# A change to a kernel

A Trainium2 kernel in raw Bass. Each change is traced through the code before it is run; then its result is given, and at the end why.

## The inputs

The reference program's inputs, by name, type and shape:

~~~text
x: float32 [32, 256, 256]
ctx_512: float32 [32, 77, 128]
L0_attn_W_theta: float32 [64, 256]
L0_attn_W_phi: float32 [64, 256]
L0_attn_W_g: float32 [256, 256]
L0_xattn_Wq: float32 [256, 1024]
L0_xattn_Wk: float32 [128, 1024]
L0_xattn_Wv: float32 [128, 1024]
L0_xattn_Wo: float32 [1024, 256]
L0_xattn_bo: float32 [256]
L0_ffn_router_indices: int32 [512, 2]
L0_ffn_routing_weights: float32 [512, 8]
L0_ffn_gate_up_proj: float32 [8, 256, 512]
L0_ffn_gate_up_proj_bias: float32 [8, 512]
L0_ffn_down_proj: float32 [8, 256, 256]
L0_ffn_down_proj_bias: float32 [8, 256]
L1_attn_Wq: float32 [256, 256]
L1_attn_Wk: float32 [256, 256]
L1_attn_Wv: float32 [256, 256]
L1_attn_Wg: float32 [256, 256]
L1_attn_Wgt: float32 [256, 16]
L1_attn_Wo: float32 [256, 256]
L1_xattn_Wq: float32 [256, 256]
L1_xattn_bq: float32 [256]
L1_xattn_Wk: float32 [128, 256]
L1_xattn_bk: float32 [256]
L1_xattn_Wv: float32 [128, 256]
L1_xattn_bv: float32 [256]
L1_ffn_gate_weight: float32 [8, 256]
L1_ffn_ln_gamma: float32 [256]
L1_ffn_ln_beta: float32 [256]
L1_ffn_wi: float32 [8, 256, 1024]
L1_ffn_wo: float32 [8, 1024, 256]
L1_ffn_conf_w1: float32 [128, 256]
L1_ffn_conf_b1: float32 [128]
L1_ffn_conf_w2: float32 [1, 128]
L1_ffn_conf_b2: float32 [1]
L1_ffn_comp_w: float32 [1, 256]
L1_ffn_comp_b: float32 [1]
~~~

## The kernel

This version passes the check below. Parts that the changes do not touch are left out, as marked.

~~~python
from contextlib import ExitStack
import concourse.bass as bass
from concourse import mybir
ALU = mybir.AluOpType
ACT = mybir.ActivationFunctionType
AX = mybir.AxisListType
F32 = mybir.dt.float32
BF16 = mybir.dt.bfloat16
I32 = mybir.dt.int32
P = 128
B, T, D = 32, 256, 256
NT = T // P
KD = D // P
LATENT = 64
def linear_attention(nc, res, ident, x_in, wthT, wphT, wgT, prefetch, router):
    L2 = 2 * LATENT
    NP = B // 2
    with ExitStack() as ctx:
        def sb(name, shape, dt=F32):
            return ctx.enter_context(nc.sbuf_tensor("A_" + name, shape, dt))
        def psum(name, shape):
            return ctx.enter_context(nc.psum_tensor("A_" + name, shape, F32))
        def sem(name):
            return ctx.enter_context(nc.semaphore("A_" + name))
# ... lines 25 to 27 left out
        xT = sb("xT", [P, 2, KD, T])
# ... lines 29 to 39 left out
        weights, x_loaded, xn_ready, xT_done, xT_ready, tp_done, tp_ready = map(
            sem, "weights x_loaded xn_ready xT_done xT_ready tp_done tp_ready".split())
        tT_done, tT_ready, uT_done, uT_ready, u_done, u_ready, v_done, v_ready, out_done, out_added = map(
# ... lines 43 to 57 left out
        def _(pool):
            def copy_x(p, i, first):
                if not first:
                    pool.wait_ge(uT_done, p - 1)
                for c in range(2):
                    nc.gpsimd.tensor_copy(xn[:, i, c], res[:, p * 2 + c]).then_inc(xn_ready, 1)
# ... lines 64 to 72 left out
        def _(pe):
            def transpose_x(p, i):
                for c in range(2):
                    pe.wait_ge(xn_ready, p * 2 + (c + 1))
                    for k in range(KD):
                        for t in range(NT):
                            last = nc.tensor.transpose(ps_xT[:, c, k, t * P:(t + 1) * P], xn[:, i, c, t, k * P:(k + 1) * P], ident[:])
                    last.then_inc(xT_done, 1)
# ... lines 81 to 105 left out
            def v_mm(p):
# ... lines 107 to 109 left out
                last.then_inc(v_done, 1)
            def out_mm(p, i):
                pe.wait_ge(v_ready, p + 1)
                pe.wait_ge(out_added, p)
                for t in range(NT):
                    for c in range(2):
                        rows = slice(c * LATENT, (c + 1) * LATENT)
# ... lines 117 to 145 left out
        def _(act):
            def copy_x(p):
                for c in range(2):
                    act.wait_ge(xT_done, p * 2 + (c + 1))
                    nc.scalar.activation(xT[:, c], ps_xT[:, c], ACT.Copy).then_inc(xT_ready, 1)
            def copy_theta(p, i):
                act.wait_ge(tT_done, p + 1)
                nc.scalar.activation(thetaT[:, i], ps_ut[:, D:D + T], ACT.Copy).then_inc(tT_ready, 1)
            def copy_uT(p):
                act.wait_ge(uT_done, p + 1)
                nc.scalar.activation(uT[:], ps_uT[:, 0:D], ACT.Copy).then_inc(uT_ready, 1)
            def copy_u(p):
                act.wait_ge(u_done, p + 1)
                nc.scalar.activation(u[:].rearrange("p k l -> p (k l)"), ps_ut[:, 0:KD * L2], ACT.Copy).then_inc(u_ready, 1)
            def copy_v(p):
                act.wait_ge(v_done, p + 1)
                nc.scalar.activation(v[:], ps_v[:, 0:D], ACT.Copy, scale=D ** -0.5).then_inc(v_ready, 1)
# ... lines 163 to 176 left out
            copy_v(NP - 1)
        @block.vector
        def _(dve):
# ... lines 180 to 183 left out
                dve.wait_ge(out_done, p + 1)
                for c in range(2):
                    last = nc.vector.tensor_tensor(res[:, p * 2 + c], res[:, p * 2 + c], ps_out[:, c], ALU.add)
                last.then_inc(out_added, 1)
            dve.wait_ge(numbers, 1)
            router.convert(nc)
            copy_tp(0)
            copy_tp(1)
            with dve.Fori(0, NP - 2) as p:
                add_out(p)
                copy_tp(p + 2)
# ... lines 195 to 205 stand in the diff
    sp.dma_start(w["bo"][:], i["L0_xattn_bo"].rearrange("(a n) -> a n", a=1).partition_broadcast(P)).then_inc(w_loaded, 16)
def cross_attention(nc, res, ident, half, eps, ctxT, ctx_loaded, w, w_loaded):
    H, HD, S = 16, 64, ctxT.shape[2]
    INNER = H * HD
    MT = INNER // P
    Q = 4
    HQ = H // Q
    KB = 3
# ... lines 214 to 237 stand in the diff
        rsum = sb("rsum", [P, U, 2 * HQ])
        rinv = sb("rinv", [P, U, 2 * HQ])
        pT = sb("pT", [P, KB, HQ, T])
        oT = sb("oT", [P, MT, T])
        ps_s = [psum(f"ps_s{i}", [P, 2, 512]) for i in range(2)]
        ps_m = psum("ps_m", [P, 4, 512])
        def sem(name):
# ... lines 245 to 257 stand in the diff
            def norm_scale(b):
                pool.wait_ge(aggr, b + 1)
                nc.gpsimd.tensor_tensor(veps[:], mv[:, :, 1], eps[:], ALU.add).then_inc(var_eps, 1)
                pool.wait_ge(var_eps, b + 1)
                nc.gpsimd.tensor_tensor(rstd[:], veps[:], half[:], ALU.pow).then_inc(rstd_ready, 1)
            def keep_residual(b):
                pool.wait_ge(xn_ready, b + 1)
                for t in range(NT):
                    last = nc.gpsimd.tensor_tensor(res[:, b, t], xn[:, t], bo[:], ALU.add)
                last.then_inc(resid_ready, 1)
            def stage_keys(j, b, first=False):
                if not first:
                    pool.wait_ge(k_done, j * 3)
                    pool.sem_inc(seen)
                nc.gpsimd.tensor_copy(ctx_k[:], ctxT[:, b:b + 2] if first else ctxT[:, bass.ds(b, 2)]).then_inc(ctxk_ready, 1)
            def stage_values(b, first=False):
                if not first:
                    pool.wait_ge(v_done, b * 2)
                    pool.sem_inc(seen)
                nc.gpsimd.tensor_copy(ctx_v[:, 0:S], ctxT[:, b]).then_inc(ctxv_ready, 1)
# ... lines 278 to 282 left out
            nc.gpsimd.memset(prob[:], 0.0).then_inc(pads_ready, 1)
            pool.wait_ge(w_loaded, 80)
# ... lines 285 to 294 left out
        def _(pe):
            def transpose_x(b, bank):
                pe.wait_ge(xn_ready, b + 1)
                for k in range(KD):
                    for t in range(NT):
                        last = nc.tensor.transpose(ps_m[:, bank, k * T + t * P:k * T + (t + 1) * P],
                                                   xn[:, t, k * P:(k + 1) * P], ident[:])
                last.then_inc(xT_done, 1)
            def project_k(g, bank):
                for i, m in enumerate(GROUPS[g]):
# ... lines 305 to 318 stand in the diff
                                          wv[:].rearrange("p (r q n) -> p q r n", r=2, q=Q)[:, q], start=True, stop=True)
                if last:
                    mm.then_inc(v_done, 1)
            def project_values(b, bank0, bank1, free0, free1):
                pe.wait_ge(ctxv_ready, b + 1)
                free0()
                project_v(0, bank0, 0, False)
                project_v(1, bank0, HQ * HD, True)
# ... lines 327 to 339 stand in the diff
                pe.wait_ge(v_ready, b * 2 + 2)
                for r in range(2):
                    for kb in range(KB):
                        for q in range(Q):
                            rows = slice(q * G, (q + 1) * G)
                            for c in range(2):
                                last = nc.tensor.matmul(ps_m[c * HD:(c + 1) * HD, q, r * T:(r + 1) * T], v[rows, par, kb, 2 * r + c],
                                                        pT[rows, kb, 2 * r + c], start=kb == 0, stop=kb == KB - 1)
                last.then_inc(av_done, 1)
            def project_out(b, t, bank):
                pe.wait_ge(oT_ready, b * 2 + 2)
                for m in range(MT):
# ... lines 352 to 423 stand in the diff
                project_k(g, g)
# ... lines 425 to 448 stand in the diff
        def _(act):
            def exponential(b, u):
                p = prob[:, u % 2].rearrange("p g h k -> p (g h) k")[:, :, 0:S]
                act.wait_ge(sub_ready, b * U + u + 1)
                nc.scalar.activation(p, p, ACT.Exp, scale=HD ** -0.5).then_inc(exp_ready, 1)
            def copy_k(j, g, bank):
                ms = GROUPS[g]
# ... lines 456 to 473 stand in the diff
                act.wait_ge(v_done, b * 2 + 2)
                nc.scalar.activation(v[:, par, 2].rearrange("p h d -> p (h d)"), ps_m[:, bank1, 0:HQ * HD], ACT.Copy)\
                    .then_inc(v_ready, 1)
            def copy_oT(b):
# ... lines 478 to 529 stand in the diff
            def norm_stats(b):
                for t in range(NT):
                    last = nc.vector.bn_stats(st[:, t], res[:, b, t])
                last.then_inc(stats, 1)
                dve.wait_ge(stats, b + 1)
                dve.sem_inc(stats_seen)
                for t in range(NT):
                    last = nc.vector.bn_aggr(mv[:, t], st[:, t])
                last.then_inc(aggr, 1)
            def norm_apply(b):
                dve.wait_ge(rstd_ready, b + 1)
                dve.wait_ge(xT_done, b)
# ... lines 542 to 546 left out
            def shift(b, u):
                sc = ps_s[u % 2][:, :, 0:HQ * S].rearrange("p g (h k) -> p g h k", k=S)
                m = mx[:, u % 2].rearrange("p (g h) -> p g h", g=2)
                dve.wait_ge(s_done, b * U + u + 1)
                nc.vector.tensor_reduce(m, sc, AX.X, ALU.max).then_inc(max_ready, 1)
                dve.wait_ge(max_ready, b * U + u + 1)
                nc.vector.tensor_tensor(prob[:, u % 2, :, :, 0:S], sc, m.unsqueeze(3).to_broadcast([P, 2, HQ, S]),
                                        ALU.subtract).then_inc(sub_ready, 1)
            def normalise(b, u, first=False):
                p = prob[:, u % 2].rearrange("p g h k -> p (g h) k")[:, :, 0:S]
                dve.wait_ge(exp_ready, b * U + u + 1)
                nc.vector.tensor_reduce(rsum[:, u], p, AX.X, ALU.add).then_inc(sum_ready, 1)
                dve.wait_ge(sum_ready, b * U + u + 1)
                nc.vector.reciprocal(rinv[:, u], rsum[:, u]).then_inc(inv_ready, 1)
                dve.wait_ge(inv_ready, b * U + u + 1)
                nc.vector.tensor_tensor(p, p, rinv[:, u].unsqueeze(2).to_broadcast([P, 2 * HQ, S]), ALU.mult).then_inc(prob_ready, 1)
                dve.wait_ge(prob_ready, b * U + u + 1)
                if not first:
                    dve.wait_ge(av_done, b)
                for g in range(2):
                    tok = slice((2 * u + g) * G, (2 * u + g + 1) * G)
                    last = nc.vector.transpose(pT[:, :, :, tok].rearrange("p a h j -> p h a j"),
                                               prob[:, u % 2, g].rearrange("p h (a j) -> p h a j", j=G))
                last.then_inc(pT_ready, 1)
# ... lines 571 to 616 stand in the diff
            for t in range(NT):
                add_out(B - 1, t)
def expert_ffn(nc, res, ident, half, idx_d, rw_d, wgu_d, bgu_d, wdn_d, bdn_d, prefetch):
    E, NTOK = wgu_d.shape[0], idx_d.shape[0]
    TI = NTOK // P
    NB = NTOK // T
    with ExitStack() as ctx:
        def sb(name, shape, dt=F32):
            return ctx.enter_context(nc.sbuf_tensor("C_" + name, shape, dt))
        def psum(name, shape):
            return ctx.enter_context(nc.psum_tensor("C_" + name, shape, F32))
# ... lines 628 to 644 left out
        xT = sb("xT", [P, KD, NTOK])
# ... lines 646 to 651 left out
        def sem(name):
            return ctx.enter_context(nc.semaphore("C_" + name))
        in_loaded, gu_loaded0, gu_loaded1, dn_loaded0, dn_loaded1, step, stats, aggr, var_eps, rstd_ready, xn_ready = map(
            sem, "in_loaded gu_loaded0 gu_loaded1 dn_loaded0 dn_loaded1 step stats aggr var_eps rstd_ready xn_ready".split())
        xT_done, xT_ready, coef_ready, cT_done, cT_ready, bias_done, acc_init = map(
            sem, "xT_done xT_ready coef_ready cT_done cT_ready bias_done acc_init".split())
        h_done, h_read, sig_ready, inter_step, inter_ready, d_done, d_read = map(
            sem, "h_done h_read sig_ready inter_step inter_ready d_done d_read".split())
# ... lines 660 to 701 left out
        def _(pe):
# ... lines 703 to 706 left out
            last.then_inc(xT_done, 1)
# ... lines 708 to 820 left out
RET_H, RET_D = 16, 16
RET_U = 4
# ... lines 823 to 833 left out
def retention_weights(nc, ctx):
    shapes = {"wqk": [P, KD, 2 * D], "wvg": [P, KD, 2 * D], "wgt": [P, KD, RET_H], "wo": [P, KD, D], "upto": [P, P],
              "after": [P, P], "head_mask": [P, 2], "block_mask": [P, P], "sel": [P, RET_H, P], "nsel": [P, RET_H, P]}
    w = {k: ctx.enter_context(nc.sbuf_tensor("D_" + k, shape, BF16 if k in ("sel", "nsel") else F32)) for k, shape in shapes.items()}
    return w, ctx.enter_context(nc.semaphore("D_w_loaded"))
# ... lines 839 to 843 left out
def gated_retention(nc, res, ident, half, eps, w, w_loaded, prefetch):
    H, HD, U = RET_H, RET_D, RET_U
    HT = H // 2
    with ExitStack() as ctx:
        def sb(name, shape, dt=F32):
            return ctx.enter_context(nc.sbuf_tensor("D_" + name, shape, dt))
        def psum(name, shape):
            return ctx.enter_context(nc.psum_tensor("D_" + name, shape, F32))
        wqk, wvg, wgt, wo, upto, after, head_mask, block_mask, sel, nsel = (w[k] for k in (
# ... lines 853 to 869 left out
        xT = sb("xT", [P, KD, T])
# ... lines 871 to 889 left out
        kT = sb("kT", [P, NT, 2, P])
# ... lines 891 to 907 left out
        ps_s = psum("ps_s", [P, 2, 512])
# ... lines 909 to 912 left out
        def sem(name):
            return ctx.enter_context(nc.semaphore("D_" + name))
        set_ready, stats, seen, aggr, var_eps, rstd_ready, xn_ready, resid_ready = map(
            sem, "set_ready stats seen aggr var_eps rstd_ready xn_ready resid_ready".split())
        xT_done, qk_done, vg_done, z_done, bc_done, bcT_done, qkT_done, qdT_done = map(
            sem, "xT_done qk_done vg_done z_done bc_done bcT_done qkT_done qdT_done".split())
        e_done, s_done, st_done, av_done, o_done, yT_done, w_done = map(
            sem, "e_done s_done st_done av_done o_done yT_done w_done".split())
        xT_ready, qk_raw, vg_raw, ssq_ready, ze_ready, zl_ready, dec_ready, qkT_ready, qdT_ready = map(
            sem, "xT_ready qk_raw vg_raw ssq_ready ze_ready zl_ready dec_ready qkT_ready qdT_ready".split())
        exp_ready, oT_ready, osq_ready, o_ready, eg_ready, yT_ready, norm_step = map(
            sem, "exp_ready oT_ready osq_ready o_ready eg_ready yT_ready norm_step".split())
        z_step, z_ready, ld_ready, f_step, f_ready, qk_ready, v_ready, att_raw, state_ready, oss_ready = map(
            sem, "z_step z_ready ld_ready f_step f_ready qk_ready v_ready att_raw state_ready oss_ready".split())
        y_step, y_ready, sg_ready, res_ready = map(sem, "y_step y_ready sg_ready res_ready".split())
# ... lines 928 to 1018 left out
        def _(pe):
            def transpose_x(b):
                pe.wait_ge(xn_ready, b + 1)
                for k in range(KD):
                    for t in range(NT):
                        last = nc.tensor.transpose(ps_f[0][:, k * T + t * P:k * T + (t + 1) * P],
                                                   xn[:, t, k * P:(k + 1) * P], ident[:])
                last.then_inc(xT_done, 1)
# ... lines 1027 to 1064 left out
            def products(b, n):
                c, r = n // 2, n % 2
                for bank in range(2):
                    rows = slice(32 * (2 * r + bank), 32 * (2 * r + bank) + 32)
# ... lines 1069 to 1072 left out
            def values(b, n):
                c, r = n // 2, n % 2
                pe.wait_ge(att_ready, b * U + n + 1)
                for e in range(2):
                    for hf in range(2):
                        for bank in range(2):
                            pair = hf * 4 + 2 * r + bank
                            rows = slice(32 * (2 * hf + bank), 32 * (2 * hf + bank) + 32)
# ... lines 1081 to 1110 left out
            def project_out(b):
                pe.wait_ge(yT_ready, b + 1)
                for t in range(NT):
                    for k in range(KD):
                        last = nc.tensor.matmul(ps_f[0][:, t * D:(t + 1) * D], yT[:, k, t * P:(t + 1) * P], wo[:, k],
                                                start=k == 0, stop=k == KD - 1)
                last.then_inc(w_done, 1)
# ... lines 1118 to 1206 left out
        def _(act):
            def exponential(b, n):
                act.wait_ge(e_done, b * U + n + 1)
                nc.scalar.activation(dexp[:, n % 2], ps_e[:].rearrange("p a n -> p (a n)"), ACT.Exp).then_inc(exp_ready, 1)
            def copy_x(b):
                act.wait_ge(xT_done, b + 1)
                nc.scalar.activation(xT[:].rearrange("p k t -> p (k t)"), ps_f[0][:], ACT.Copy).then_inc(xT_ready, 1)
# ... lines 1214 to 1244 left out
            def copy_oT(b):
                act.wait_ge(av_done, b * U + U)
                nc.scalar.activation(oT[:], ps_oT[:], ACT.Copy).then_inc(oT_ready, 1)
# ... lines 1248 to 1313 left out
        def _(dve):
            def norm_stats(b):
# ... lines 1316 to 1442 left out
    shapes = {"bq": [P, KD], "bk": [P, KD], "bvc": [P, KD], "wqT": [P, KD, D], "wk": [P, D], "wv": [P, D + EXPERTS],
              "wvT": [P, KD, P], "bv": [S, D + EXPERTS]}
# ... lines 1445 to 1455 left out
    S = w["bv"].shape[0]
    sp.dma_start(w["bv"][:, 0:D], i["L1_xattn_bv"].rearrange("(a n) -> a n", a=1).partition_broadcast(S)).then_inc(w_loaded, 16)
def cross_attention_and_tokens(nc, res, ident, ones, ctxT, w, w_loaded, logits, tok_scale, gate_bias, gammaT, betaT, gateT, x5_d, fin_late, x5_late, out_late, out):
    S = ctxT.shape[2]
# ... lines 1460 to 1462 left out
    with ExitStack() as ctx:
        def sb(name, shape, dt=F32):
            return ctx.enter_context(nc.sbuf_tensor("E_" + name, shape, dt))
        def psum(name, shape):
            return ctx.enter_context(nc.psum_tensor("E_" + name, shape, F32))
        def sem(name):
            return ctx.enter_context(nc.semaphore("E_" + name))
        wqT, wk, wv, wvT, bq, bk, bvc, bv = (w[k] for k in ("wqT", "wk", "wv", "wvT", "bq", "bk", "bvc", "bv"))
# ... lines 1471 to 1489 left out
        xT = sb("xT", [P, KD, T])
        ctx_cur = sb("ctx_cur", [P, S])
        kT = sb("kT", [P, KD, S])
# ... lines 1493 to 1495 left out
        prob = sb("prob", [P, NT, S])
        rsum = sb("rsum", [P, NT])
        rinv = sb("rinv", [P, NT])
        pT = sb("pT", [S, NT, P])
# ... lines 1500 to 1504 left out
        ps_s = psum("ps_s", [P, 512])
# ... lines 1506 to 1512 left out
        xT_done, k_done, kq_done, v_done, s_done, pT_done, o_done = map(
# ... lines 1514 to 1516 left out
        xT_ready, k_ready, kq_ready, v_ready, max_ready, exp_ready, pT_ready, inv_ready, res_ready = map(
# ... lines 1518 to 1593 left out
        def _(pe):
            def transpose_x(b):
                pe.wait_ge(xn_ready, b + 1)
                for k in range(KD):
                    for t in range(NT):
                        last = nc.tensor.transpose(ps_x[:, k, t * P:(t + 1) * P], xn[:, t, k * P:(k + 1) * P], ident[:])
                last.then_inc(xT_done, 1)
            def project_k(b):
                pe.wait_ge(ctx_ready, b + 1)
                for m in range(KD):
                    last = nc.tensor.matmul(k_out[:, m], wk[:, m * P:(m + 1) * P], ctx_cur[:], start=True, stop=True)
                last.then_inc(k_done, 1)
# ... lines 1606 to 1611 left out
            def project_v(b):
                pe.wait_ge(v_ready, b)
                nc.tensor.matmul(ps_v[0:S, 0:D + E], ctx_cur[:], wv[:], start=True, stop=True).then_inc(v_done, 1)
            def scores(b):
# ... lines 1616 to 1630 left out
            def values(b):
                pe.wait_ge(pT_ready, b + 1)
                pe.wait_ge(v_ready, b + 1)
                pe.wait_ge(res_ready, b * NT)
                for t in range(NT):
                    last = nc.tensor.matmul(ps_o[:, t, 0:D + E], pT[:, t], v[:], start=True, stop=True)
                last.then_inc(o_done, 1)
# ... lines 1638 to 1672 left out
        def _(act):
            def copy_x(b):
                act.wait_ge(xT_done, b + 1)
                nc.scalar.activation(xT[:], ps_x[:], ACT.Copy).then_inc(xT_ready, 1)
            def copy_k(b):
                act.wait_ge(k_done, b + 1)
                for m in range(KD):
                    last = nc.scalar.activation(kT[:, m], k_out[:, m], ACT.Identity, bias=bk[:, m:m + 1])
                last.then_inc(k_ready, 1)
# ... lines 1682 to 1684 left out
            def exponential(b):
                act.wait_ge(max_ready, b + 1)
                for t in range(NT):
                    nc.scalar.activation(prob[:, t], s_out[:, t, 0:S], ACT.Exp, bias=nmx[:, t:t + 1],
                                         accum_out=rsum[:, t:t + 1]).then_inc(exp_ready, 1)
# ... lines 1690 to 1719 left out
        def _(dve):
            def norm_stats(first, last_of):
                for i, b in enumerate((first, last_of)):
                    if b is not None:
                        for t in range(NT):
                            last = nc.vector.bn_stats(st[:, i, t], res[:, b, t])
                last.then_inc(stats, 1)
# ... lines 1727 to 1746 left out
            def copy_v(b):
                dve.wait_ge(v_done, b + 1)
                nc.vector.tensor_tensor(v[:], ps_v[0:S, 0:D + E], bv[:], ALU.add).then_inc(v_ready, 1)
# ... lines 1750 to 1814 left out
        def sb(name, shape, dt=F32):
            return ctx.enter_context(nc.sbuf_tensor("R_" + name, shape, dt))
# ... lines 1817 to 1838 left out
def route(nc, ones, logits, tok_scale, gate_bias, before, table, capacity, xg, router, prefetch):
# ... lines 1840 to 1843 left out
    with ExitStack() as ctx:
        def sb(name, shape, dt=F32):
            return ctx.enter_context(nc.sbuf_tensor("G_" + name, shape, dt))
        def sem(name):
            return ctx.enter_context(nc.semaphore("G_" + name))
# ... lines 1849 to 1852 left out
        first = sb("first", [P, NTILE])
# ... lines 1854 to 1857 left out
        prob = sb("prob", [P, NTILE])
# ... lines 1859 to 1969 left out
def moe_ffn(nc, ident, half, gammaT, betaT, table, x5_d, xg, wi, wo, w_in, wi_d, wo_d, out, x5_late, out_late, capacity):
    E, _, I = wi_d.shape
    NTOK = x5_d.shape[0]
    TI, MI = capacity // P, I // P
    EPS = 1e-5
    rows = out.rearrange("b t d -> (b t) d")
    with ExitStack() as ctx:
        def sb(name, shape, dt=F32):
            return ctx.enter_context(nc.sbuf_tensor("H_" + name, shape, dt))
        def psum(name, shape):
            return ctx.enter_context(nc.psum_tensor("H_" + name, shape, F32))
        def sem(name):
            return ctx.enter_context(nc.semaphore("H_" + name))
# ... lines 1983 to 1997 left out
        stats, seen, aggr, var_eps, rstd_ready, ng_ready, xT_done, tok_ready, h_done, h_ready, d_done, sum_ready, fin_ready = map(
# ... lines 1999 to 2043 left out
            def body(e, u, more, more2):
                if more:
                    norm_scale(e * 2 + 1, EPS)
                norm_scale(e * 2 + 2 if more else E * 2 - 1, EPS / 4)
                keep_slots(e, u)
                if more2:
                    gather(e + 2, u, None)
                scatter(e)
# ... lines 2052 to 2064 left out
            def transpose(e):
                pe.wait_ge(ng_ready, e + 1)
                for k in range(KD):
                    for t in range(TI):
                        last = nc.tensor.transpose(ps_x[k][:, t * P:(t + 1) * P], ng[:, t, k * P:(k + 1) * P], ident[:])
                last.then_inc(xT_done, 1)
# ... lines 2071 to 2112 left out
            def body(e, more):
                for m in range(MI):
                    act.wait_ge(h_done, e * MI + m + 1)
                    nc.scalar.activation(hT[:, m], ps_h[m % 2][:], ACT.Gelu).then_inc(h_ready, 1)
                if more:
                    tokens(e + 1)
# ... lines 2119 to 2169 left out
def program(nc, i, out):
    with ExitStack() as ctx:
# ... lines 2172 to 2176 left out
        NTOK, E = B * T, i["L1_ffn_wi"].shape[0]
        router = RouterNumbers(nc, ctx, NTOK // P, E, CAPACITY)
        ctxT = ctx.enter_context(nc.sbuf_tensor("ctxT", [P, B, i["ctxT"].shape[2]], F32))
# ... lines 2180 to 2190 left out
        with ExitStack() as cross:
            w, w_loaded = cross_attention_weights(nc, cross, i["L0_xattn_Wk"].shape[1])
# ... lines 2193 to 2197 left out
        before = ctx.enter_context(nc.sbuf_tensor("before", [P, P], F32))
# ... lines 2199 to 2207 left out
        with ExitStack() as single:
# ... lines 2209 to 2218 left out
            with ExitStack() as retention:
                w, w_loaded = retention_weights(nc, retention)
                expert_ffn(nc, res, ident, half, i["L0_ffn_router_indices"], i["L0_ffn_routing_weights"], i["L0_ffn_gate_up"],
                           i["L0_ffn_gate_up_bias"], i["L0_ffn_down_proj"], i["L0_ffn_down_proj_bias"],
                           lambda sp: load_retention_weights(sp, w, w_loaded, i))
                gated_retention(nc, res, ident, half, eps, w, w_loaded, prefetch_single)
# ... lines 2225 to 2229 left out
        I = wi_d.shape[2]
        xg = ctx.enter_context(nc.sbuf_tensor("xg", [P, 2, CAPACITY // P, D], F32))
        wi = ctx.enter_context(nc.sbuf_tensor("wi", [P, 2, KD, I], F32))
        wo = ctx.enter_context(nc.sbuf_tensor("wo", [P, 2, I // P, D], F32))
        w_in = [ctx.enter_context(nc.semaphore(f"w_in{u}")) for u in range(2)]
        def prefetch_experts(sp):
            for e in range(2):
                load_experts(sp, wi, wo, w_in, wi_d, wo_d, e, e)
        route(nc, ones, logits, tok_scale, gate_bias, before, table, CAPACITY, xg, router, prefetch_experts)
        moe_ffn(nc, ident, half, gammaT, betaT, table, x5_d, xg, wi, wo, w_in, wi_d, wo_d, out, x5_late, out_late, CAPACITY)
CAPACITY = 512
def kernel(**inputs):
    import ml_dtypes
    import numpy as np
    import concourse.bacc as bacc
# ... lines 2245 to 2253 stand in the diff
        arrays[k] = given[k]
    w, bias = given["L0_ffn_gate_up_proj"], given["L0_ffn_gate_up_proj_bias"]
    arrays["L0_ffn_gate_up"] = np.concatenate([w[..., ::2], w[..., 1::2]], -1)
    arrays["L0_ffn_gate_up_bias"] = np.concatenate([bias[:, ::2], bias[:, 1::2]], -1).reshape(len(bias), -1, P).transpose(2, 0, 1)
    for k in ("L1_xattn_bq", "L1_xattn_Wk", "L1_xattn_bk", "L1_xattn_Wv", "L1_xattn_bv", "L1_ffn_ln_gamma", "L1_ffn_ln_beta",
              "L1_ffn_wi", "L1_ffn_wo"):
        arrays[k] = given[k]
    arrays["L1_xattn_WvT"] = given["L1_xattn_Wv"].T
    arrays["L1_xattn_WqT"], arrays["L1_ffn_gateT"] = given["L1_xattn_Wq"].T, given["L1_ffn_gate_weight"].T
    arrays["L1_attn_wqk"] = np.concatenate([given["L1_attn_Wq"], given["L1_attn_Wk"]], 1)
    placed = np.concatenate([np.arange(h * RET_D, (h + 1) * RET_D) for h in retention_positions()])
    arrays["L1_attn_wvg"] = np.concatenate([given["L1_attn_Wv"], given["L1_attn_Wg"][:, placed]], 1)
    arrays["L1_attn_wgt"], arrays["L1_attn_wo"] = given["L1_attn_Wgt"], given["L1_attn_Wo"][placed]
    row, col = np.arange(P)[:, None], np.arange(P)[None, :]
    arrays["before"] = (row < col).astype(np.float32) - 1
    arrays["upto"] = ((row <= col) / 16).astype(np.float32)
    arrays["after"] = ((row > col) / 16).astype(np.float32)
    arrays["head_mask"] = ((row // RET_D % 2 == np.arange(2)) / 4).astype(np.float32)
    arrays["block_mask"] = ((row // RET_D == col // RET_D) / 4).astype(np.float32)
# ... lines 2273 to 2276 left out
    arrays = {k: np.ascontiguousarray(a) for k, a in arrays.items()}
# ... lines 2278 to 2282 left out
~~~

## The check

Each version is built for the chip and then run in the instruction-level simulator with its race detector on. The run must end, and the outputs must be finite and agree with the reference within bounds. A version can fail by a data race, a semaphore race, a deadlock, NaN or inf, wrong values, a read of memory that it has not written, or a refusal by the build. The simulator fills memory that was never written with NaN and refuses most reads of bytes that still belong to an earlier tile. The race detector takes semaphore waits and drains, with what follows from them, as order. Queue order serves between TensorE's matmuls and transposes, except in the row-tile case below; on another engine it does not order a compute instruction's write after an earlier compute instruction's read, whatever the distance. It also counts as data races, when nothing orders them, two engines on one PSUM bank and 32-partition quadrant, reads included; two matmuls from different row tiles of one tiling mode into one bank and quadrant; and two Pool instructions in which different Q7 cores both read or both write the same 16 partitions, the cores being counted from each operand's start partition. A wait on an engine's compute instruction covers its earlier compute instructions. Most reads of SBUF or PSUM bytes last written under another tensor's name are refused, padding included.

## Change 1, to the kernel above

~~~diff
--- before.py
+++ after.py
@@ -195,11 +195,11 @@
             add_out(NP - 2)
             add_out(NP - 1)
 def cross_attention_weights(nc, ctx, inner):
-    shapes = {"wqT": [P, inner // P, D], "wk": [P, inner], "wv": [P, inner], "wo": [P, inner // P, D], "bo": [P, D]}
+    shapes = {"wq": [P, KD, inner], "wk": [P, inner], "wv": [P, inner], "wo": [P, inner // P, D], "bo": [P, D]}
     w = {k: ctx.enter_context(nc.sbuf_tensor("B_" + k, shape, F32)) for k, shape in shapes.items()}
     return w, ctx.enter_context(nc.semaphore("B_w_loaded"))
 def load_cross_attention_weights(sp, w, w_loaded, i):
-    sp.dma_start(w["wqT"][:], i["L0_xattn_WqT"].rearrange("(m p) n -> p m n", p=P)).then_inc(w_loaded, 16)
+    sp.dma_start(w["wq"][:], i["L0_xattn_Wq"].rearrange("(k p) n -> p k n", p=P)).then_inc(w_loaded, 16)
     sp.dma_start(w["wk"][:], i["L0_xattn_Wk"]).then_inc(w_loaded, 16)
     sp.dma_start(w["wv"][:], i["L0_xattn_Wv"]).then_inc(w_loaded, 16)
     sp.dma_start(w["wo"][:], i["L0_xattn_Wo"].rearrange("(k p) n -> p k n", p=P)).then_inc(w_loaded, 16)
@@ -214,24 +214,23 @@
     G = 32
     U = T // (2 * G)
     GROUPS = [range(0, 3), range(3, 6), range(6, 8)]
-    STEPS = [(k, g) for k in range(KD) for g in range(3)]
-    NA = len(STEPS)
+    NQ = MT // 2
     with ExitStack() as ctx:
         def sb(name, shape, dt=F32):
             return ctx.enter_context(nc.sbuf_tensor("B_" + name, shape, dt))
         def psum(name, shape):
             return ctx.enter_context(nc.psum_tensor("B_" + name, shape, F32))
-        wqT, wk, wv, wo, bo = (w[k] for k in ("wqT", "wk", "wv", "wo", "bo"))
+        wq, wk, wv, wo, bo = (w[k] for k in ("wq", "wk", "wv", "wo", "bo"))
         st = sb("st", [P, NT, 6])
         mv = sb("mv", [P, NT, 2])
         veps = sb("veps", [P, NT])
         rstd = sb("rstd", [P, NT])
         xn = sb("xn", [P, NT, D])
-        xT = sb("xT", [P, 2, KD, T])
+        xT = sb("xT", [P, KD, T])
+        qT = sb("qT", [P, MT, T])
         ctx_k = sb("ctx_k", [P, 2, S])
         ctx_v = sb("ctx_v", [P, KB * G])
         kT = sb("kT", [P, MT, 2, S])
-        xk = sb("xk", [P, 2, KD, H, S])
         v = sb("v", [P, 2, KB, HQ, HD])
         mx = sb("mx", [P, 2, 2 * HQ])
         prob = sb("prob", [P, 2, 2, HQ, KB * G])
@@ -245,13 +244,12 @@
             return ctx.enter_context(nc.semaphore("B_" + name))
         stats, stats_seen, aggr, var_eps, rstd_ready, xn_ready, resid_ready, ctxk_ready, ctxv_ready, pads_ready, seen = map(
             sem, "stats stats_seen aggr var_eps rstd_ready xn_ready resid_ready ctxk_ready ctxv_ready pads_ready seen".split())
-        s_done, av_done, xk_done, k_done, v_done, xT_done, w_done = map(
-            sem, "s_done av_done xk_done k_done v_done xT_done w_done".split())
-        exp_ready, pT_ready, oT_ready, xk_ready, k_ready, v_ready, xT_ready = map(
-            sem, "exp_ready pT_ready oT_ready xk_ready k_ready v_ready xT_ready".split())
+        s_done, av_done, q_done, k_done, v_done, xT_done, w_done = map(
+            sem, "s_done av_done q_done k_done v_done xT_done w_done".split())
+        exp_ready, pT_ready, oT_ready, q_ready, k_ready, v_ready, xT_ready = map(
+            sem, "exp_ready pT_ready oT_ready q_ready k_ready v_ready xT_ready".split())
         max_ready, sub_ready, sum_ready, inv_ready, prob_ready, res_ready = map(
             sem, "max_ready sub_ready sum_ready inv_ready prob_ready res_ready".split())
-        xk_ready2 = sem("xk_ready2")
         block = ctx.enter_context(nc.Block())
         @block.gpsimd
         def _(pool):
@@ -305,14 +303,13 @@
                     last = nc.tensor.matmul(ps_m[:, bank, i * 2 * S:(i + 1) * 2 * S], wk[:, m * P:(m + 1) * P],
                                             ctx_k[:].rearrange("p b s -> p (b s)"), start=True, stop=True)
                 last.then_inc(k_done, 1)
-            def fold_keys(n, banks):
-                k, g = STEPS[n]
-                for i, m in enumerate(GROUPS[g]):
-                    for c in range(2):
-                        rows = slice(c * HD, (c + 1) * HD)
-                        last = nc.tensor.matmul(ps_m[:, banks[c], i * 2 * S:(i + 1) * 2 * S], wqT[rows, m, k * P:(k + 1) * P],
-                                                kT[rows, m].rearrange("p b s -> p (b s)"), start=True, stop=True)
-                last.then_inc(xk_done, 1)
+            def project_q(n, bank):
+                for i in range(2):
+                    m = 2 * n + i
+                    for k in range(KD):
+                        last = nc.tensor.matmul(ps_m[:, bank, i * T:(i + 1) * T], wq[:, k, m * P:(m + 1) * P], xT[:, k],
+                                                start=k == 0, stop=k == KD - 1)
+                last.then_inc(q_done, 1)
             def project_v(kb, bank, col, last):
                 for q in range(Q):
                     mm = nc.tensor.matmul(ps_m[q * G:(q + 1) * G, bank, col:col + HQ * HD], ctx_v[:, kb * G:(kb + 1) * G],
@@ -327,13 +324,15 @@
                 free1()
                 project_v(2, bank1, 0, True)
             def scores(u, par):
-                for g in range(2):
-                    for k in range(KD):
+                for r in range(2):
+                    for turn in range(2):
                         for q in range(Q):
-                            last = nc.tensor.matmul(
-                                ps_s[u % 2][q * G:(q + 1) * G, g, 0:HQ * S], xT[:, par, k, (2 * u + g) * G:(2 * u + g + 1) * G],
-                                xk[:, par, k].rearrange("p (r q c) s -> p q r (c s)", r=2, q=Q)[:, q],
-                                start=k == 0, stop=k == KD - 1)
+                            for c in range(2):
+                                g, rows = (turn + c) % 2, slice(c * HD, (c + 1) * HD)
+                                col = (2 * r + c) * S
+                                last = nc.tensor.matmul(ps_s[u % 2][q * G:(q + 1) * G, g, col:col + S],
+                                                        qT[rows, r * Q + q, (2 * u + g) * G:(2 * u + g + 1) * G],
+                                                        kT[rows, r * Q + q, par], start=True, stop=True)
                 last.then_inc(s_done, 1)
             def values(b, par):
                 pe.wait_ge(pT_ready, b * U + U)
@@ -352,72 +351,54 @@
                     last = nc.tensor.matmul(ps_m[:, bank, 0:D], oT[:, m, t * P:(t + 1) * P], wo[:, m],
                                             start=m == 0, stop=m == MT - 1)
                 last.then_inc(w_done, 1)
-            def nothing():
-                pass
-            def even(b, j, prev, more):
+            def project_values(b, prev):
+                pe.wait_ge(ctxv_ready, b + 1)
+                if prev:
+                    pe.wait_ge(res_ready, b * 2 - 3)
+                project_v(0, 0, 0, False)
+                project_v(1, 0, HQ * HD, True)
+                if prev:
+                    pe.wait_ge(res_ready, b * 2 - 2)
+                project_v(2, 1, 0, True)
+            def project_keys(j):
+                pe.wait_ge(ctxk_ready, j + 1)
+                project_k(0, 3)
+                pe.wait_ge(xT_ready, j * 2 + 1)
+                project_k(1, 2)
+                pe.wait_ge(k_ready, j * 3 + 1)
+                project_k(2, 3)
+            def project_queries(b, keys):
+                pe.wait_ge(xT_ready, b + 1)
+                for n in range(NQ):
+                    if n >= 2:
+                        pe.wait_ge(q_ready, b * NQ + (n - 1))
+                    elif keys is not None:
+                        pe.wait_ge(k_ready, keys * 3 + 2 + n)
+                    project_q(n, 2 + n % 2)
+            def body(b, par, prev=True, keys=None, more=True):
                 nb = b + 1
                 pe.wait_ge(sub_ready, b * U + 1)
-                scores(2, 0)
+                scores(2, par)
                 pe.wait_ge(sub_ready, b * U + 2)
-                scores(3, 0)
+                scores(3, par)
                 if prev:
                     project_out(b - 1, 0, 0)
                     project_out(b - 1, 1, 1)
-                transpose_x(nb, 2)
                 if more:
-                    pe.wait_ge(ctxk_ready, j + 2)
-                    project_k(0, 3)
-                    pe.wait_ge(xT_ready, nb + 1)
-                    project_k(1, 2)
-                    pe.wait_ge(k_ready, j * 3 + 4)
-                    project_k(2, 3)
-                else:
-                    pe.wait_ge(xT_ready, nb + 1)
-                project_values(nb, 0, 1, (lambda: pe.wait_ge(res_ready, b * 2 - 1)) if prev else nothing,
-                               (lambda: pe.wait_ge(res_ready, b * 2)) if prev else nothing)
-                pe.wait_ge(sub_ready, b * U + 3)
-                scores(0, 1)
-                pe.wait_ge(sub_ready, b * U + 4)
-                scores(1, 1)
-                pe.wait_ge(v_ready, nb * 2 + 2)
-                if more:
-                    pe.wait_ge(k_ready, j * 3 + 6)
-                values(b, 0)
-            def odd(b, j, more):
-                nb = b + 1
-                pe.wait_ge(sub_ready, b * U + 1)
-                scores(2, 1)
-                pe.wait_ge(sub_ready, b * U + 2)
-                scores(3, 1)
-                if more:
-                    pe.wait_ge(oT_ready, b * 2)
-                    fold_keys(0, (2, 3))
-                project_out(b - 1, 0, 0)
-                if more:
-                    pe.wait_ge(xk_ready, j * NA + 7)
-                    fold_keys(1, (2, 3))
-                project_out(b - 1, 1, 1)
-                if more:
-                    pe.wait_ge(xk_ready, j * NA + 8)
-                    fold_keys(2, (2, 3))
-                    pe.wait_ge(res_ready, b * 2 - 1)
-                    transpose_x(nb, 0)
-                    project_values(nb, 1, 0, lambda: pe.wait_ge(res_ready, b * 2), lambda: pe.wait_ge(xT_ready, nb + 1))
-                    pe.wait_ge(xk_ready, j * NA + 9)
-                    fold_keys(3, (2, 3))
+                    transpose_x(nb, 2)
+                    if keys is not None:
+                        project_keys(keys)
+                    project_queries(nb, keys)
+                    project_values(nb, prev)
+                    pe.wait_ge(sub_ready, b * U + 3)
+                    pe.wait_ge(q_ready, nb * NQ + NQ)
+                    scores(0, 1 - par)
+                    pe.wait_ge(sub_ready, b * U + 4)
+                    scores(1, 1 - par)
                     pe.wait_ge(v_ready, nb * 2 + 2)
-                    fold_keys(4, (0, 1))
-                    pe.wait_ge(xk_ready, j * NA + 10)
-                    fold_keys(5, (2, 3))
-                    pe.wait_ge(sub_ready, b * U + 3)
-                    pe.wait_ge(xk_ready, j * NA + 12)
-                    pe.wait_ge(xk_ready2, j * 2 + 4)
-                    scores(0, 0)
-                    pe.wait_ge(sub_ready, b * U + 4)
-                    scores(1, 0)
                 else:
                     pe.wait_ge(res_ready, b * 2)
-                values(b, 1)
+                values(b, par)
             pe.wait_ge(w_loaded, 80)
             pe.wait_ge(ctxk_ready, 1)
             for g in range(3):
@@ -425,24 +406,22 @@
             transpose_x(0, 3)
             pe.wait_ge(k_ready, 3)
             pe.wait_ge(xT_ready, 1)
-            for n in range(NA):
+            for n in range(NQ):
                 if n >= 2:
-                    pe.wait_ge(xk_ready, n - 1)
-                fold_keys(n, (n % 2 * 2, n % 2 * 2 + 1))
-            pe.wait_ge(xk_ready2, 1)
-            project_values(0, 0, 1, lambda: pe.wait_ge(xk_ready, NA - 1), nothing)
-            pe.wait_ge(xk_ready, NA)
-            pe.wait_ge(xk_ready2, 2)
+                    pe.wait_ge(q_ready, n - 1)
+                project_q(n, 2 + n % 2)
+            project_values(0, False)
+            pe.wait_ge(q_ready, NQ)
             scores(0, 0)
             scores(1, 0)
             pe.wait_ge(v_ready, 2)
-            even(0, 0, False, True)
-            odd(1, 0, True)
+            body(0, 0, prev=False)
+            body(1, 1, keys=1)
             with pe.Fori(1, B // 2 - 1) as j:
-                even(j * 2, j, True, True)
-                odd(j * 2 + 1, j, True)
-            even(B - 2, B // 2 - 1, True, False)
-            odd(B - 1, B // 2 - 1, False)
+                body(j * 2, 0)
+                body(j * 2 + 1, 1, keys=j + 1)
+            body(B - 2, 0)
+            body(B - 1, 1, more=False)
             project_out(B - 1, 0, 0)
             project_out(B - 1, 1, 1)
         @block.scalar
@@ -456,18 +435,14 @@
                 act.wait_ge(k_done, j * 3 + (g + 1))
                 nc.scalar.activation(kT[:, ms[0]:ms[-1] + 1].rearrange("p m b s -> p (m b s)"), ps_m[:, bank, 0:len(ms) * 2 * S],
                                      ACT.Copy).then_inc(k_ready, 1)
-            def copy_folded(j, n, banks):
-                k, g = STEPS[n]
-                ms = GROUPS[g]
-                act.wait_ge(xk_done, j * NA + (n + 1))
-                for c in range(2 if n < NA - 2 else 1):
-                    last = nc.scalar.activation(xk[:, :, k].rearrange("p b (m c) s -> p c m b s", c=2)[:, c, ms[0]:ms[-1] + 1],
-                                                ps_m[:, banks[c], 0:len(ms) * 2 * S].rearrange("p (m b s) -> p m b s", b=2, s=S),
-                                                ACT.Copy)
-                last.then_inc(xk_ready, 1)
-            def copy_x(b, par, bank):
+            def copy_q(b):
+                for n in range(NQ):
+                    act.wait_ge(q_done, b * NQ + (n + 1))
+                    nc.scalar.activation(qT[:, 2 * n:2 * n + 2].rearrange("p m t -> p (m t)"), ps_m[:, 2 + n % 2], ACT.Copy)\
+                        .then_inc(q_ready, 1)
+            def copy_x(b, bank):
                 act.wait_ge(xT_done, b + 1)
-                nc.scalar.activation(xT[:, par].rearrange("p k t -> p (k t)"), ps_m[:, bank], ACT.Copy).then_inc(xT_ready, 1)
+                nc.scalar.activation(xT[:].rearrange("p k t -> p (k t)"), ps_m[:, bank], ACT.Copy).then_inc(xT_ready, 1)
             def copy_v(b, par, bank0, bank1):
                 act.wait_ge(v_done, b * 2 + 1)
                 nc.scalar.activation(v[:, par, 0:2].rearrange("p a h d -> p (a h d)"), ps_m[:, bank0], ACT.Copy).then_inc(v_ready, 1)
@@ -478,52 +453,37 @@
                 act.wait_ge(av_done, b + 1)
                 for r in range(2):
                     nc.scalar.activation(oT[:, 4 * r:4 * r + 4], ps_m[:, :, r * T:(r + 1) * T], ACT.Copy).then_inc(oT_ready, 1)
-            def even(b, j, prev, more):
+            def body(b, par, prev=True, keys=None, more=True):
                 nb = b + 1
                 if prev:
                     copy_oT(b - 1)
                 exponential(b, 1)
                 exponential(b, 2)
+                if more:
+                    copy_x(nb, 2)
+                if keys is not None:
+                    copy_k(keys, 0, 3)
                 exponential(b, 3)
-                copy_x(nb, 1, 2)
+                if keys is not None:
+                    copy_k(keys, 1, 2)
+                    copy_k(keys, 2, 3)
                 if more:
-                    copy_k(j + 1, 0, 3)
-                    copy_k(j + 1, 1, 2)
-                    copy_k(j + 1, 2, 3)
-                copy_v(nb, 1, 0, 1)
-                exponential(nb, 0)
-            def odd(b, j, more):
-                nb = b + 1
-                copy_oT(b - 1)
-                exponential(b, 1)
-                if more:
-                    copy_folded(j + 1, 0, (2, 3))
-                exponential(b, 2)
-                if more:
-                    copy_folded(j + 1, 1, (2, 3))
-                exponential(b, 3)
-                if more:
-                    copy_folded(j + 1, 2, (2, 3))
-                    copy_x(nb, 0, 0)
-                    copy_v(nb, 0, 1, 0)
-                    copy_folded(j + 1, 3, (2, 3))
-                    copy_folded(j + 1, 4, (0, 1))
-                    copy_folded(j + 1, 5, (2, 3))
+                    copy_q(nb)
+                    copy_v(nb, 1 - par, 0, 1)
                     exponential(nb, 0)
             for g in range(3):
                 copy_k(0, g, g)
-            copy_x(0, 0, 3)
-            for n in range(NA):
-                copy_folded(0, n, (n % 2 * 2, n % 2 * 2 + 1))
+            copy_x(0, 3)
+            copy_q(0)
             copy_v(0, 0, 0, 1)
             exponential(0, 0)
-            even(0, 0, False, True)
-            odd(1, 0, True)
+            body(0, 0, prev=False)
+            body(1, 1, keys=1)
             with act.Fori(1, B // 2 - 1) as j:
-                even(j * 2, j, True, True)
-                odd(j * 2 + 1, j, True)
-            even(B - 2, B // 2 - 1, True, False)
-            odd(B - 1, B // 2 - 1, False)
+                body(j * 2, 0)
+                body(j * 2 + 1, 1, keys=j + 1)
+            body(B - 2, 0)
+            body(B - 1, 1, more=False)
             copy_oT(B - 1)
         @block.vector
         def _(dve):
@@ -571,46 +531,35 @@
             def add_out(b, t):
                 dve.wait_ge(w_done, b * 2 + t + 1)
                 nc.vector.tensor_tensor(res[:, b, t], res[:, b, t], ps_m[:, t, 0:D], ALU.add).then_inc(res_ready, 1)
-            def copy_folded(j, n, bank):
-                k, g = STEPS[n]
-                ms = GROUPS[g]
-                dve.wait_ge(xk_done, j * NA + (n + 1))
-                nc.vector.tensor_copy(xk[:, :, k].rearrange("p b (m c) s -> p c m b s", c=2)[:, 1, ms[0]:ms[-1] + 1],
-                                      ps_m[:, bank, 0:len(ms) * 2 * S].rearrange("p (m b s) -> p m b s", b=2, s=S)).then_inc(xk_ready2, 1)
-            def body(b, j=None, first=False, more=True):
+            def body(b, first=False, more=True):
                 nb = b + 1
+                if more:
+                    norm_stats(nb)
                 normalise(b, 0, first)
                 normalise(b, 1, first)
-                shift(b, 2)
-                if more:
-                    norm_stats(nb)
-                shift(b, 3)
                 if more:
                     norm_apply(nb)
+                shift(b, 2)
+                shift(b, 3)
                 normalise(b, 2, first)
                 if not first:
                     dve.wait_ge(resid_ready, b)
                     add_out(b - 1, 0)
                     add_out(b - 1, 1)
                 normalise(b, 3, first)
-                if j is not None:
-                    copy_folded(j + 1, 4, 1)
-                    copy_folded(j + 1, 5, 3)
                 if more:
                     shift(nb, 0)
                     shift(nb, 1)
             dve.wait_ge(pads_ready, 2)
             norm_stats(0)
             norm_apply(0)
-            copy_folded(0, 4, 1)
-            copy_folded(0, 5, 3)
             shift(0, 0)
             shift(0, 1)
             body(0, first=True)
-            body(1, 0)
+            body(1)
             with dve.Fori(1, B // 2 - 1) as j:
                 body(j * 2)
-                body(j * 2 + 1, j)
+                body(j * 2 + 1)
             body(B - 2)
             body(B - 1, more=False)
             dve.wait_ge(resid_ready, B)
@@ -2245,9 +2194,8 @@
     from concourse.bass_utils import run_bass_kernel_spmd
     nc = bacc.Bacc("TRN2", target_bir_lowering=False, num_devices=1)
     given = {k: np.asarray(v) for k, v in inputs.items()}
-    arrays = {k: given[k] for k in ("x", "L0_xattn_Wk", "L0_xattn_Wv", "L0_xattn_Wo", "L0_xattn_bo")}
+    arrays = {k: given[k] for k in ("x", "L0_xattn_Wq", "L0_xattn_Wk", "L0_xattn_Wv", "L0_xattn_Wo", "L0_xattn_bo")}
     arrays["ctxT"] = given["ctx_512"].transpose(0, 2, 1)
-    arrays["L0_xattn_WqT"] = given["L0_xattn_Wq"].T
     for k in ("L0_attn_W_theta", "L0_attn_W_phi", "L0_attn_W_g"):
         arrays[k + "T"] = given[k].T
     for k in ("L0_ffn_router_indices", "L0_ffn_routing_weights", "L0_ffn_down_proj", "L0_ffn_down_proj_bias"):
~~~

### Trace

1. Hunks in order.
 - Weights: `wqT` becomes `wq` [P, KD, inner], loaded from `L0_xattn_Wq`. The `w_loaded` total stays 80.
 - Buffers: `xk` goes, `qT` [P, MT, T] arrives, and `xT` becomes a single buffer. `STEPS` and `NA` become `NQ` = 4.
 - Semaphores: `xk_done`, `xk_ready` and `xk_ready2` become `q_done` and `q_ready`.
 - PE: `fold_keys` becomes `project_q`. `scores` now contracts 64 rows of `qT` and `kT`. `even`/`odd` become `body`, and the prologue changes.
 - ACT: `copy_q` replaces `copy_folded`, `copy_x` has no parity, and there is a new `body`.
 - DVE: its `copy_folded` goes, and `norm_stats` and `norm_apply` move earlier.
 - Host: the untransposed Wq is passed.

2. Shapes and space. Wq is [256, 1024], and `"(k p) n -> p k n"` gives [128, 2, 1024], which matches `wq`. `qT` costs 8*256*4 = 8192 bytes per partition. `xT` halves, and `xk`, with 2*2*16*S floats, is removed. Space shrinks. In `project_q`, `wq[:, k, m*P:...]` with `xT[:, k]` gives q transposed for block m. The output is 256 columns at i*T, so two blocks fill exactly 512 fp32, one bank. Group i=0 finishes before i=1 starts, so clearing the written-bits destroys no open sum.

3. Head mapping. Block m = r*4+q and half c is head 8r+2q+c. It lands in quadrant q, column slot 2r+c. The old view `(r q c)` had the same order, so softmax and `values` keep the right heads. No K accumulation over k is needed, because 64 rows are the whole head. All writes use `start=True` on disjoint columns, and nothing accumulates later.

4. Prologue banks. `project_k` fills banks 0, 1 and 2, and `transpose_x(0, 3)` fills bank 3. `k_ready` 3 and `xT_ready` 1 are awaited, so `project_q(0, 2)` and `project_q(1, 3)` find free banks. n=2 waits `q_ready` 1 and n=3 waits `q_ready` 2, each releasing the right bank. `project_values(0, False)` uses banks 0 and 1, which `k_ready` 3 freed. `q_ready` 4 precedes the scores.

5. Body 0 and body 1 on PE. For b=0, `transpose_x(1, 2)` finds bank 2 released by `q_ready` 4. `project_queries(1, None)` waits `xT_ready` 2 and then uses banks 2 and 3. For b=1, `project_out(0, 0, 0)` waits `oT_ready` 2, so all four banks have been read by `copy_oT(0)`. `project_keys(1)` puts group 0 in bank 3. It waits `xT_ready` 3, the copy for batch 2, before bank 2, and `k_ready` 4 before bank 3 again. The queries wait `k_ready` 5 for bank 2 and 6 for bank 3. All counts match the ACT order `copy_x(2)`, three `copy_k`, `copy_q(2)`.

6. Middle trip, j=5, b=11, nb=12, keys=6. `xT_ready` is 13, and `project_keys` asks 6*2+1 = 13. `k_ready` asks 19, 20 and 21, the copies of key pair 6. `q_ready` asks 50 and 51 and finally 52. `project_values(12, True)` asks `res_ready` 21 and 22, the two `add_out(10, ...)`. These agree.

7. Are single `xT`, `qT` and `kT` overwritten too soon? `copy_x(nb)` waits for `xT_done`, whose transpose comes after the last `project_q(b)`. `copy_q(nb)` waits for `q_done`, later than `scores(3, par)`. `copy_k(keys)` waits for `k_done`, also later than all scores of the old pair. A wait on PE's later instruction covers the earlier reads, so these three reuses are ordered.

8. DVE and ACT progress. `norm_apply(nb)` waits for `rstd_ready` and for `xT_done` nb, which the previous body supplies. ACT's `exponential(b, 2)` depends on `shift(b, 2)` and comes before `copy_x`. `add_out(b - 1, ...)` needs only `exp(b, 2)` and `w_done`. `exponential(b, 3)` follows `copy_k(keys, 0, 3)`, which needs only `ctxk_ready`. No cycle shows in the printed lines. The Pool loop's order is left out, so its interleaving of `stage_keys` with `norm_scale` cannot be verified.

9. `norm_stats(nb)` rewrites `st` and `mv`. The previous `norm_apply` waited for `rstd_ready`, which Pool raises after `aggr` and after reading `mv`. That closes the reuse of `st` and, against Pool's read, that of `mv`; `norm_apply`'s own reads of `mv` are covered by the wait for `stats` ahead of `bn_aggr`.

10. Last trip, b=31, `more=False`: `res_ready` 62 frees banks 0 and 1, `oT_ready` 62 frees banks 2 and 3, and `values(31, 1)` may write all four.

11. Row tiles in `scores`. `rows = slice(c * HD, (c + 1) * HD)` gives contraction rows 0-63 for c=0 and 64-127 for c=1, two row tiles of one tiling mode. The output quadrant is q. With `g = (turn + c) % 2`, r=0, turn=0, q=0 writes bank 0 from c=0 and bank 1 from c=1. Those two are apart.

12. Do later turns stay apart too? At r=0, turn=1, q=0, c=0 writes g=1: bank 1, quadrant 0, columns 0 to S. The c=1 matmul of turn 0 wrote bank 1, quadrant 0, columns S to 2S, seven matmuls earlier. The row tiles differ while bank and quadrant are equal. Between them stand only the c=0 matmul's other neighbours q=1..3. No `wait_ge` stands inside `scores`, and the only increment is `last.then_inc(s_done, 1)` at the end. The same crossing recurs from turn 1 to the next r.

13. Does distance close it? The eight matmuls of a turn occupy eight different 64x32 tiles, which the array can run together. The c=0, q=0 tile becomes free for turn 1 just as the c=1, q=0 tile is finishing. The Trainium skill, on PSUM, says two TensorE writes from different row tiles of one tiling mode into one bank and quadrant raise a collision, and that software must synchronise them. In-order starts and ends do not keep two writes from overlapping. `values` differs: it pairs each row tile q with its own bank q, and the removed `fold_keys` gave each c its own bank. The new alternation only separates neighbours.

14. Weighing. Operands, counts, bank releases and head order hold in the printed lines. The remaining fault is the unsynchronised crossing of row tiles in `scores`, met already at `scores(0, 0)`. The forecast is a data race. The doubt is whether a gap of seven matmuls is accepted as order; the stated rule gives no such allowance.

Verdict before the run: it fails with a data race (chance of passing: 42 in 100).

### Result

The version failed with a data race.

~~~text
PsumBankConflict: PSUM bank conflict (core 0): PE WRITE(B_ps_s0) and the earlier PE WRITE(B_ps_s0) both use PSUM bank 1, partitions 0-31, and nothing orders them: the earlier instruction is PE instruction #522 and engine PE is only synchronized with PE instructions through #508. PSUM collision: two Tensor Engine matmuls from different row tiles (stationary operands at SBUF partitions 64 and 0, tiling mode 64x32) write the same PSUM bank quadrant (partitions 0-31 and 0-31) without ordering. The PE array runs different row tiles of one tiling mode concurrently; on trn2 this is NRT error 1004 (PSUM_COLLISION) at 4 or more fp32 columns per matmul and silently wrong sums at 1-2 columns.
Prior Instruction I-758 :  PE Matmult out=[dt.float32@B_ps_s0_set+589:[[1024, 32], [1, 77]]] in=[dt.float32@B_kT_set+78848:[[1232, 64], [1, 77]], dt.float32@B_qT_set+131104:[[2048, 64], [1, 32]]] start_tensor_calc=True stop_tensor_calc=True tile_size=(64, 32) tile_position=(64, 0) 
Current Instruction I-765 :  PE Matmult out=[dt.float32@B_ps_s0_set+512:[[1024, 32], [1, 77]]] in=[dt.float32@B_kT_set:[[1232, 64], [1, 77]], dt.float32@B_qT_set+32:[[2048, 64], [1, 32]]] start_tensor_calc=True stop_tensor_calc=True tile_size=(64, 32) tile_position=(0, 0) 
~~~

## Trying a fix

Step 12 found this crossing: #522, the earlier write at SBUF partition 64, and I-765 at partition 0 share bank 1, partitions 0-31, of `B_ps_s0`. Ordering reaches only #508. Giving each row half c its own bank removes the crossing; `shift` must then restore head order.

~~~diff
--- before.py
+++ after.py
@@ -326,10 +326,10 @@
             def scores(u, par):
                 for r in range(2):
-                    for turn in range(2):
+                    for g in range(2):
                         for q in range(Q):
                             for c in range(2):
-                                g, rows = (turn + c) % 2, slice(c * HD, (c + 1) * HD)
-                                col = (2 * r + c) * S
-                                last = nc.tensor.matmul(ps_s[u % 2][q * G:(q + 1) * G, g, col:col + S],
+                                rows = slice(c * HD, (c + 1) * HD)
+                                col = (2 * g + r) * S
+                                last = nc.tensor.matmul(ps_s[u % 2][q * G:(q + 1) * G, c, col:col + S],
                                                         qT[rows, r * Q + q, (2 * u + g) * G:(2 * u + g + 1) * G],
                                                         kT[rows, r * Q + q, par], start=True, stop=True)
@@ -506,10 +506,11 @@
                 last.then_inc(xn_ready, 1)
             def shift(b, u):
-                sc = ps_s[u % 2][:, :, 0:HQ * S].rearrange("p g (h k) -> p g h k", k=S)
-                m = mx[:, u % 2].rearrange("p (g h) -> p g h", g=2)
+                sc = ps_s[u % 2][:, :, 0:HQ * S].rearrange("p c (a k) -> p c a k", k=S)
+                m = mx[:, u % 2].rearrange("p (a c) -> p c a", c=2)
+                p = prob[:, u % 2].rearrange("p g h k -> p (g h) k").rearrange("p (a c) k -> p c a k", c=2)[:, :, :, 0:S]
                 dve.wait_ge(s_done, b * U + u + 1)
                 nc.vector.tensor_reduce(m, sc, AX.X, ALU.max).then_inc(max_ready, 1)
                 dve.wait_ge(max_ready, b * U + u + 1)
-                nc.vector.tensor_tensor(prob[:, u % 2, :, :, 0:S], sc, m.unsqueeze(3).to_broadcast([P, 2, HQ, S]),
+                nc.vector.tensor_tensor(p, sc, m.unsqueeze(3).to_broadcast([P, 2, HQ, S]),
                                         ALU.subtract).then_inc(sub_ready, 1)
             def normalise(b, u, first=False):
~~~

Rows 0-63 now write only bank 0 and rows 64-127 only bank 1 of each `ps_s`. Slot 2g+r in bank c maps to flat index 4g+2r+c of `mx` and `prob`, so later readers keep their order. No count or space total changes. The risks are the strided views in `shift` and a deadlock hidden so far, because the Pool loop's order is not printed. Chance of passing: 77 in 100.

The patched version passed the check.

The run confirms the cure: each row half now keeps to one bank of a `ps_s` pair, and the outputs agree, so the regrouped views in `shift` restore head order. It also ends, which answers the forecast's deadlock doubt in the simulator; the patched version was not run on a chip. No wait is added. What goes is the alternation of `g` between neighbouring matmuls. The edits in `scores` and `shift` ran together, so none is proven alone.

## Why change 1 failed

The deciding rule is in the message and on the Trainium skill's PSUM page: different row tiles of one tiling mode must not write one bank and quadrant without synchronisation; the message reports the pair although its columns are disjoint. In-order start and end are not that synchronisation.

The starting kernel's `scores` took all 128 rows of `xT` and `xk`, so it had a single row tile, and the queue order of TensorE served.

A chip is exposed too: at 77 columns the rule gives error 1004. This kernel on a chip: not run.

The trace in hindsight. The forecast was right. Step 12 decided it, with step 13 supplying the rule.

Step 6 is false in "`q_ready` asks 50 and 51": 12*4+1 and 12*4+2 are 49 and 50; its final 52 is right. Step 8's "needs only `exp(b, 2)` and `w_done`" omits `dve.wait_ge(resid_ready, b)`, and its "which needs only `ctxk_ready`" is too narrow: on PE `project_keys` stands behind `transpose_x(nb, 2)`, which waits for `xn_ready`. Step 12's "only the c=0 matmul's other neighbours q=1..3" is false: six matmuls stand between, both c for q=1..3.

Step 8 left the Pool loop open; the patched version leaves that loop as it was and ran to the end, which closes the deadlock doubt in the simulator. The message settles step 14's doubt: the gap is not taken as order.

To carry over. When a contraction is split into row tiles, for instance from 128 rows into 64-row halves, list for each matmul its row tile, bank and quadrant over the whole loop nest. Wherever two row tiles of one tiling mode meet in one bank and quadrant, order the two writes by synchronisation, move them to different banks or quadrants, or keep both matmuls in a single row tile, however many matmuls lie between.
